# A change to a kernel

A Trainium2 kernel in raw Bass. Each change is traced through the code before it is run; then its result is given, and at the end why.

## The inputs

The reference program's inputs, by name, type and shape:

~~~text
x: float32 [3125, 48]
src: int32 [53125]
dst: int32 [53125]
edge_attr_40: float32 [53125, 40]
edge_weight: float32 [53125]
node_type_119: int32 [3125]
node_vec: float32 [3125]
L0_gnn_timestep: float32 [1]
L0_gnn_Wtm: float32 [128, 128]
L0_gnn_btm: float32 [128]
L0_gnn_W_in: float32 [48, 144]
L0_gnn_b_in: float32 [144]
L0_gnn_g_in: float32 [144]
L0_gnn_be_in: float32 [144]
L0_gnn_Wt1: float32 [128, 432]
L0_gnn_bt1: float32 [432]
L0_gnn_Wc1: float32 [144, 432]
L0_gnn_bc1: float32 [432]
L0_gnn_g1: float32 [432]
L0_gnn_be1: float32 [432]
L0_gnn_Wt2: float32 [128, 144]
L0_gnn_bt2: float32 [144]
L0_gnn_Wc2: float32 [432, 144]
L0_gnn_bc2: float32 [144]
L0_gnn_g2: float32 [144]
L0_gnn_be2: float32 [144]
L0_gnn_W_out: float32 [144, 48]
L0_gnn_b_out: float32 [48]
L0_gnn_g_out: float32 [48]
L0_gnn_be_out: float32 [48]
L1_gnn_W_self1: float32 [48, 48]
L1_gnn_W_neigh1: float32 [48, 48]
L1_gnn_b1: float32 [48]
L1_gnn_W_self2: float32 [48, 48]
L1_gnn_W_neigh2: float32 [48, 48]
L1_gnn_b2: float32 [48]
L3_gnn_W1: float32 [48, 40]
L3_gnn_b1: float32 [48]
L3_gnn_W2: float32 [48, 48]
L3_gnn_b2: float32 [48]
L3_gnn_emb: float32 [119, 32]
L3_gnn_adaptW: float32 [32, 32]
L3_gnn_gamma: float32 [48]
L3_gnn_beta: float32 [48]
~~~

## The kernel

This version passes the check below. Parts that the changes do not touch are left out, as marked.

~~~python
from contextlib import ExitStack
import numpy as np
import concourse.bass as bass
from concourse import mybir
F32 = mybir.dt.float32
F16 = mybir.dt.float16
I32 = mybir.dt.int32
ALU = mybir.AluOpType
ACT = mybir.ActivationFunctionType
AX = mybir.AxisListType.X
N, E, C, RBF, NEL, GD = 3125, 53125, 48, 40, 119, 32
P = 128
NT = -(-N // P)
NP = NT * P
TAIL = N - (NT - 1) * P
C3, C9 = 3 * C, 9 * C
C2P = 2 * C
EPS = 1e-5
LOW = 4096.0
WIN = 16
NWIN = -(-N // WIN)
NC = NWIN * WIN
CODE = 64
WCH = 4
NCHUNK = 4 * (-(-E // 512))
EP = NCHUNK * P
NB = NCHUNK // 4
QT = [6, 6, 6, 7]
QCOL = [0, 768, 1536, 2304]
QW = [768, 768, 768, NC - 2304]
QMAX = max(QW)
SW = 7 * P
M2, M3 = 4, 2
R2, R3 = C9 // M2, C3 // M3
# ... lines 35 to 42 stand in the diff
    return a, b, float(2 * np.pi - a - b)
def build(nc, d, out):
    with ExitStack() as ctx:
# ... lines 46 to 49 left out
        adj = sb("adj", [P, NT, NC], F16)
        big = sb("big", [P, 3600], F32)
        H = sb("H", [P, 7200], F16)
        S = sb("S", [P, 3, SW], F32)
        X = sb("X", [P, NT, C], F32)
        dinv_q = sb("dinv_q", [P, QMAX], F32)
        wreg = sb("wreg", [P, 1296], F32)
        bnst = sb("bnst", [P, M2, 8, 6], F32)
        mv = sb("mv", [P, M2, 2], F32)
        dinv = sb("dinv", [P, NT], F32)
        rdeg = sb("rdeg", [P, NT], F32)
        nvec = sb("nvec", [P, NT], F32)
        rtot = sb("rtot", [P, NT], F32)
        stat = sb("stat", [P, 2, NT], F32)
        sq = sb("sq", [P, C3], F32)
        comb = sb("comb", [P, C], F32)
        pidx = sb("pidx", [P, 1], F32)
        half = sb("half", [P, 1], F32)
        cols = sb("cols", [P, 31], F32)
# ... lines 69 to 72 left out
        ps = ctx.enter_context(nc.psum_tensor("ps", [P, 8, 512], F32))
        G_d = nc.dram_tensor("gate_edges", [NB, P, 4 * C], F32, kind="Internal").ap()
        E1_d = nc.dram_tensor("emb_src_edges", [NB, P, 4 * GD], F32, kind="Internal").ap()
        TN1_d = nc.dram_tensor("emb_nodes", [NP, GD], F32, kind="Internal").ap()
        HV_d = nc.dram_tensor("hv_nodes", [NP, HROW], F32, kind="Internal").ap()
# ... lines 78 to 83 stand in the diff
        hT = big[:, 1200:2400].rearrange("p (t f) -> p t f", f=C)
# ... lines 85 to 90 stand in the diff
        rst = big[:, 0:M2 * QMAX].rearrange("p (m w) -> p m w", w=QMAX)
        Sflat = S[:, :, :].rearrange("p a b -> p (a b)")
# ... lines 93 to 101 stand in the diff
        embT = wreg[0:GD, 704:704 + NEL]
        adaT = wreg[0:GD, 824:824 + GD]
# ... lines 104 to 133 left out
        cmp_w = Hf[0:104, 2320:2320 + NWIN * 4].rearrange("p (g w) -> p g w", g=4)
        attr = Sflat[0:RBF, 0:1024].rearrange("p (b e) -> p b e", b=2)
# ... lines 136 to 164 stand in the diff
                      ("bc2", M3), ("bt2", M3), ("g2", M3), ("be2", M3), ("tstep", 1)):
            CB[nm] = (at, w)
            at += w
        def col(nm, rows=P):
            a, w = CB[nm]
            return cols[0:rows, a:a + w]
        names = """in_small in_edges in_types in_x in_cw tables_tt tables_T t_onehot t_mm t_evac tn_stored
# ... lines 172 to 179 left out
            bn_mm bn_cent bn_sq bn_aff
# ... lines 181 to 188 stand in the diff
                self.eng, self.sem, self.n = eng, semaphore, 0
# ... lines 190 to 197 left out
        GROUPS = [1, 3, 3, 1, 1, 1, 1, 1]
        UNIT0 = [4 * sum(GROUPS[:i]) for i in range(9)]
        NODE_ORDER = {3: 0, 4: 1, 5: 2, 6: 3, 7: 4}
        FLIPS = [(x, list(range(y, min(y + 4, x + 1)))) for x in range(NT) for y in range(0, x + 1, 4)]
# ... lines 202 to 208 stand in the diff
                eng.wait_ge(s["n1_done"], sum(QT[:q + 1]))
# ... lines 210 to 213 left out
        def bc(ap, n):
            return ap.broadcast_to(n)
# ... lines 216 to 222 left out
        for nm, r in (("bc1", R2), ("bt1", R2), ("g1", R2), ("be1", R2),
                      ("bc2", R3), ("bt2", R3), ("g2", R3), ("be2", R3)):
            small.append((col(nm, r), d[nm]))
        @block.sync
        def _(sp):
# ... lines 228 to 237 left out
            sp.wait_ge(s["padz"], 1)
            def load_attr(b, par):
                sp.wait_ge(s["silu_done"], b + 1)
                sp.dma_start(attr[:, par, :], d["edge_attr"][:, bass.ds(b * 512, 512)]).then_inc(s[f"attr_in{par}"], 16)
            def store_gate(b, par):
                sp.wait_ge(s["g_evac"], b + 3)
                sp.dma_start(G_d[bass.ds(b, 1), :, :].rearrange("o p f -> (o p) f"), gst[:, par, :]).then_inc(s[f"gstored{par}"], 16)
            load_attr(0, 0)
# ... lines 246 to 252 stand in the diff
                sp.dma_start(o, i).then_inc(s["w0_in"], 16)
            with sp.Fori(0, NB // 2 - 1) as i:
# ... lines 255 to 318 left out
            sp.dma_start(lcw, d["edge_weight"]).then_inc(s["late_in"], 16)
            for q in range(4):
                sp.wait_ge(s["hv_ready"], q + 1)
                t0, t1 = 6 * q, 6 * q + QT[q]
                sp.dma_start(HV_d[P * t0:P * t1, 0:C].rearrange("(t p) f -> p t f", p=P), hT[:, t0:t1, :]).then_inc(s["hv_stored"], 16)
            sp.wait_ge(s["e1_st0"], 16 * NB)
            sp.wait_ge(s["e1_st1"], 16 * NB)
            def load_late(b, par):
# ... lines 327 to 341 stand in the diff
            step = Chain(pool, s["pool_step"])
            g.iota(pidx[:, :], [[0, 1]], base=0, channel_multiplier=1, allow_small_or_imprecise_dtypes=True).then_inc(s["consts"], 1)
            g.iota(iota16, [[1, P]], base=0, channel_multiplier=0, allow_small_or_imprecise_dtypes=True).then_inc(s["consts"], 1)
            g.iota(iota_w, [[CODE, NT], [1, WIN]], base=0, channel_multiplier=0, allow_small_or_imprecise_dtypes=True).then_inc(s["consts"], 1)
            g.memset(ones16, 1.0).then_inc(s["ones_ready"], 1)
            g.iota(wtab, [[WIN, NWIN]], base=0, channel_multiplier=0, allow_small_or_imprecise_dtypes=True).then_inc(s["consts"], 1)
            pool.wait_ge(s["consts"], 4)
# ... lines 349 to 360 left out
                pool.sem_inc(s["pool_passed"], 1)
                g.tensor_scalar(key[:, slot, 1, :, :], key[:, slot, 1, :, :], float(WIN), -1.0, ALU.min, ALU.max).then_inc(s["pool_step"], 1)
# ... lines 363 to 374 left out
                    pool.sem_inc(s["pool_passed"], 1)
# ... lines 376 to 382 left out
            def gather_batch(i, par, more=True):
                b = i * 2 + par
                pool.wait_ge(s[f"e1_in{par}"], i * 16 + 16)
                pool.sem_inc(s["pool_passed"], 1)
                first = isinstance(b, int) and b == 0
# ... lines 388 to 400 left out
                gather_batch(i, 1)
# ... lines 402 to 421 stand in the diff
            step = Chain(dve, s["dve_step"])
            dve.sem_inc(s["onehots_built"], 3)
            dve.sem_inc(s["g_evac"], 2)
            step(v.memset(w1t[:, C:P], 0.0))
            dve.wait_ge(s["consts"], 2)
# ... lines 427 to 476 left out
            def cutoff(wd, k, r, m, act_at):
# ... lines 478 to 486 left out
                step(v.tensor_scalar(r, r, 1.0, None, ALU.add))
# ... lines 488 to 499 stand in the diff
                v.tensor_copy(tn[:, 8 * j:8 * j + n, 0:2 * GD], ps[:, 4 + j, 0:64 * n].rearrange("p (t f) -> p t f", f=64)).then_inc(s["t_evac"], 1)
            def window_onehots(pair, slot, half_):
# ... lines 502 to 504 left out
                dve.wait_ge(s["win_done"], w + 1)
                for k in range(WCH):
                    v.tensor_scalar(mov[:, par, k, :], iota_w, key[:, slot, 0, half_, k:k + 1], None, ALU.is_equal)
                    last = v.tensor_scalar(sta[:, par, k, :], iota16, key[:, slot, 2, half_, k:k + 1], None, ALU.is_equal)
# ... lines 509 to 528 left out
            def sqrt_of(a, n, rows=P, meanwhile=()):
                nsq[0] += 1
                v.tensor_copy(sq[0:rows, 0:n], a).then_inc(s["var_ready"], 1)
# ... lines 532 to 538 stand in the diff
                out_h, tmp = out_h[:, t0:t1, :], tmp[:, t0:t1, :]
                mean, var = stat[:, 0, t0:t1], stat[:, 1, t0:t1]
                step(v.tensor_reduce(mean, src, AX, ALU.add))
                step(v.tensor_scalar(mean, mean, 1.0 / C, None, ALU.mult))
                step(v.tensor_tensor(out_h, src, bc(mean.unsqueeze(2), [P, n, C]), ALU.subtract))
                step(v.tensor_tensor(tmp, out_h, out_h, ALU.mult))
                step(v.tensor_reduce(var, tmp, AX, ALU.add))
                step(v.tensor_scalar(var, var, 1.0 / C, EPS, ALU.mult, ALU.add))
                sqrt_of(var, n, meanwhile=meanwhile)
                step(v.reciprocal(var, sq[:, 0:n]))
                scale = bc(var.unsqueeze(2), [P, n, C])
                if positive:
                    step(v.scalar_tensor_tensor(out_h, out_h, 0.0, scale, ALU.max, ALU.mult))
                else:
                    step(v.tensor_tensor(out_h, out_h, scale, ALU.mult))
# ... lines 554 to 592 left out
            def diagonal(op):
                for t in range(NT):
                    wd = min(P, NC - P * t)
                    i = v.tensor_tensor(adj[0:wd, t, P * t:P * t + wd], adj[0:wd, t, P * t:P * t + wd], ident16[0:wd, 0:wd], op)
                return i
# ... lines 598 to 606 left out
            def split(val, hview, scale=None, rest=None, relu=False, meanwhile=None):
                k = nsplit[0] = nsplit[0] + NPART
                k -= NPART
                rest = val if rest is None else rest
                def scaled(n):
                    if n == NPART:
                        return
                    a_, b_ = PARTS[n]
                    x_ = val[:, a_:b_, :]
                    if scale is None:
                        dve.sem_inc(s["h_scaled"], 1)
                    elif relu:
                        v.scalar_tensor_tensor(x_, x_, 0.0, bc(scale[:, a_:b_].unsqueeze(2), list(x_.shape)), ALU.max, ALU.mult).then_inc(s["h_scaled"], 1)
                    else:
                        v.tensor_tensor(x_, x_, bc(scale[:, a_:b_].unsqueeze(2), list(x_.shape)), ALU.mult).then_inc(s["h_scaled"], 1)
                scaled(0)
                for n, (a_, b_) in enumerate(PARTS):
                    scaled(n + 1)
                    if n == 0 and meanwhile is not None:
                        meanwhile()
                    if scale is not None:
                        dve.wait_ge(s["h_scaled"], k + n + 1)
                    dve.wait_ge(s["h_hi"], k + n + 1)
                    grouped = "p t (g f) -> p t g f"
                    v.tensor_tensor(rest[:, a_:b_, :].rearrange(grouped, f=C), val[:, a_:b_, :].rearrange(grouped, f=C), hview[:, a_:b_, :, 0, :],
                                    ALU.subtract).then_inc(s["h_res"], 1)
# ... lines 633 to 651 left out
            v.tensor_scalar(wreg[0:C2P, 0:C3], wreg[0:C2P, 0:C3], half[0:C2P, 0:1], None, ALU.mult).then_inc(s["w1_ready"], 1)
# ... lines 653 to 662 left out
            v.tensor_scalar(wreg[0:C2P, :], wreg[0:C2P, :], half[0:C2P, 0:1], None, ALU.mult).then_inc(s["w1_ready"], 1)
# ... lines 664 to 690 left out
            def fold(i, rows, m, F, gc, bc_, win):
# ... lines 692 to 713 left out
                dst = bigC3 if F == C3 else hA
# ... lines 715 to 724 left out
            ins.then_inc(s["w1_ready"], 1)
# ... lines 726 to 729 left out
# ... lines 730 to 741 stand in the diff
                step(v.tensor_tensor(hY[:, t0:t0 + n, :], hY[:, t0:t0 + n, :], bc(wreg[:, C3:C3 + C].unsqueeze(1), [P, n, C]), ALU.add))
            node_quarters(3, out_conv)
            dve.wait_ge(s["ident_in"], 16)
            diagonal(ALU.subtract).then_inc(s["adj_noi"], 1)
# ... lines 746 to 753 left out
            dve.sem_inc(s["w1_ready"], 1)
# ... lines 755 to 764 left out
            def sage(dst, relu):
                def fn(p_, t0, n):
                    a = hT[:, t0:t0 + n, :]
                    step(v.tensor_tensor(a, p_, bc(rdeg[:, t0:t0 + n].unsqueeze(2), [P, n, C]), ALU.mult))
                    step(v.tensor_tensor(a, a, hY[:, t0:t0 + n, :], ALU.add))
                    if relu:
                        step(v.tensor_scalar(dst[:, t0:t0 + n, :], a, 0.0, None, ALU.max))
                    else:
                        step(v.tensor_tensor(dst[:, t0:t0 + n, :], dst[:, t0:t0 + n, :], a, ALU.add))
# ... lines 774 to 781 left out
            def sage_end(p_, t0, n):
# ... lines 783 to 789 stand in the diff
                if not ys:
                    continue
                n, wx = len(ys), min(P, NC - P * x)
                src_ = ps[:, 4 + k % 4, 0:n * 64].bitcast(F16).rearrange("p (j c) -> p j c", j=n)[:, :, 0:wx]
# ... lines 794 to 864 stand in the diff
            act.sem_inc(s["silu_done"], 2)
            act.sem_inc(s["win_evac"], 2)
# ... lines 867 to 902 left out
            def sqrt_served(n, rows=P):
                nsq[0] += 1
                act.wait_ge(s["var_ready"], nsq[0])
                a.activation(sq[0:rows, 0:n], sq[0:rows, 0:n], ACT.Sqrt).then_inc(s["std_ready"], 1)
# ... lines 907 to 910 left out
            def split(val, hview, rest=None):
                k = nsplit[0]
                nsplit[0] += NPART
                rest = val if rest is None else rest
                def high(n):
                    if n == NPART:
                        return
                    a_, b_ = PARTS[n]
                    act.wait_ge(s["h_scaled"], k + n + 1)
                    a.activation(hview[:, a_:b_, :, 0, :], val[:, a_:b_, :].rearrange("p t (g f) -> p t g f", f=C), ACT.Copy).then_inc(s["h_hi"], 1)
                high(0)
                for n, (a_, b_) in enumerate(PARTS):
# ... lines 923 to 936 stand in the diff
            def bn_square(k, val, out_sq):
                for n, (a_, b_) in enumerate(PARTS):
                    act.wait_ge(s["bn_cent"], NPART * k + n + 1)
                    a.activation(out_sq[:, a_:b_, :], val[:, a_:b_, :], ACT.Square).then_inc(s["bn_sq"], 1)
                sqrt_served(val.shape[2])
            def relu_blocks(i, rows, m, bias):
                for q in range(4):
                    hw = QW[q] // 2
# ... lines 945 to 966 left out
            act.wait_ge(s["w1_ready"], 4)
# ... lines 968 to 971 left out
            evac_quarters(4)
            split(hA, H1, hT)
# ... lines 974 to 1012 stand in the diff
            for k in range(4):
                ins = mm(ps[0:1, 3, 0:NWIN], ones1[0:104, :], cmp_w[:, k, :], start=(k == 0), stop=(k == 3))
# ... lines 1015 to 1017 left out
            mm(ps[:, 0, 0:1], wtm, tw[:, 4:5], start=True, stop=True).then_inc(s["t_mm1"], 1)
# ... lines 1019 to 1198 left out
            feature_conv(1, R2, M2, wreg[:, :].rearrange("p (g f) -> p g f", g=3))
# ... lines 1200 to 1212 stand in the diff
                    spmm(i, q, 0, H1, (lambda: node_tiles(i, q - 1, wv)) if q else None)
                    if q == 0 and meanwhile is not None:
                        meanwhile()
                node_tiles(i, 3, wv)
# ... lines 1217 to 1243 left out
            for k, (x, ys) in enumerate(FLIPS):
# ... lines 1245 to 1251 left out
                for j, y in enumerate(ys):
                    if y != x:
                        nc.tensor.transpose(cols_[:, P * j:P * j + P], adj[:, x, P * y:P * y + P], id16)
                    ins = nc.tensor.transpose(rows_[0:wx, P * j:P * j + P], adj[:, y, P * x:P * x + wx], id16)
# ... lines 1256 to 1283 stand in the diff
    from concourse.bass_utils import run_bass_kernel_spmd as _run
    def arr(name):
        return np.asarray(x[name])
    def by_chunk(a, fill):
        full = np.full(EP, fill, a.dtype)
        full[:E] = a
        return np.ascontiguousarray(full.reshape(NCHUNK, P).T)
    def by_tile(a):
        full = np.zeros(NP, a.dtype)
# ... lines 1293 to 1304 left out
    ins = {
        "x": xp, "src": by_chunk(arr("src"), NP - 1), "dst": by_chunk(arr("dst"), NP - 1),
        "edge_attr": attr, "edge_weight": by_chunk(arr("edge_weight"), 0.0),
        "node_type": types, "node_vec": by_tile(arr("node_vec")),
        "freq": np.concatenate([freqs, freqs]), "timestep": arr(L0 + "timestep"),
        "Wtm": arr(L0 + "Wtm"), "btm": arr(L0 + "btm"), "W_in": arr(L0 + "W_in"), "b_in": arr(L0 + "b_in"),
# ... lines 1311 to 1319 left out
    for nm in ("bc1", "bt1", "g1", "be1"):
        ins[nm] = by_block(arr(L0 + nm), M2)
    for nm in ("bc2", "bt2", "g2", "be2"):
        ins[nm] = by_block(arr(L0 + nm), M3)
# ... lines 1324 to 1333 left out
~~~

## The check

Each version is built for the chip and then run in the instruction-level simulator with its race detector on. The run must end, and the outputs must be finite and agree with the reference within bounds. A version can fail by a data race, a semaphore race, a deadlock, NaN or inf, wrong values, a read of memory that it has not written, or a refusal by the build. The simulator fills memory that was never written with NaN and refuses most reads of bytes that still belong to an earlier tile.

## Change 1, to the kernel above

~~~diff
--- before.py
+++ after.py
@@ -35,8 +35,15 @@
 HALF = NC // 2
 SC = 7
 SCW = NC // SC
-HROW = C + GD + 2
+HROW = C + GD
 CA = C + 1
+SA = 4
+SB = NC // SA
+SH = SB // 2
+FG = 3
+FW = C // FG
+NTB = -(-SB // P)
+LB = 4
 def two_pi_parts():
     a = 6.28125
     b = float(np.float32(2 * np.pi - a))
@@ -78,6 +85,9 @@
         DI_d = nc.dram_tensor("dinv_row", [NP], F32, kind="Internal").ap()
         R2_d = nc.dram_tensor("relu2", [R2, M2, NC], F32, kind="Internal").ap()
         R3_d = nc.dram_tensor("relu3", [R3, M3, NC], F32, kind="Internal").ap()
+        XQ_d = nc.dram_tensor("x_nodes", [NTB * P * SA, C], F32, kind="Internal").ap()
+        HQ_d = nc.dram_tensor("h_nodes", [NTB * P * SA, C], F32, kind="Internal").ap()
+        TQ_d = nc.dram_tensor("tot_nodes", [NTB * P * SA], F32, kind="Internal").ap()
         ID_d = nc.dram_tensor("identity", [P, P], F16, kind="Internal").ap()
         bigC3 = big[:, :].rearrange("p (t f) -> p t f", f=C3)
         hA = big[:, 0:1200].rearrange("p (t f) -> p t f", f=C)
@@ -85,6 +95,8 @@
         hY = big[:, 2400:3600].rearrange("p (t f) -> p t f", f=C)
         H1 = H[:, 0:2400].rearrange("p (t g h f) -> p t g h f", g=1, h=2, f=C)
         H3 = H[:, :].rearrange("p (t g h f) -> p t g h f", g=3, h=2, f=C)
+        H98 = H[:, 0:NT * (C2P + 2)].rearrange("p (t m) -> p t m", m=C2P + 2)
+        H1n = H98[:, :, 0:C2P].rearrange("p t (g h f) -> p t g h f", g=1, f=C)
         Hf = H[:, :].bitcast(F32)
         HfC3 = Hf.rearrange("p (t f) -> p t f", f=C3)
         Hf1 = Hf[:, 0:1200].rearrange("p (t f) -> p t f", f=C)
@@ -93,9 +105,7 @@
         early = adj[:, :, :].rearrange("p a b -> p (a b)").bitcast(F32)
         typ = early[:, 0:NP].bitcast(I32)
         onehot_t = early[:, NP:2 * NP]
-        tn = early[:, 2 * NP:2 * NP + NT * 66].rearrange("p (t f) -> p t f", f=66)
-        nv_hi = early[:, 2 * NP + NT * 66:2 * NP + NT * 67].bitcast(F16)[:, 0:NT]
-        nv_lo = early[:, 2 * NP + NT * 67:2 * NP + NT * 68].bitcast(F16)[:, 0:NT]
+        tn = early[:, 2 * NP:2 * NP + NT * 64].rearrange("p (t f) -> p t f", f=64)
         wtm = wreg[:, 0:128]
         wt1 = wreg[:, 128:560]
         wt2 = wreg[:, 560:704]
@@ -136,29 +146,45 @@
         silu = Sflat[0:C + 1, 1024:2048].rearrange("p (b e) -> p b e", b=2)
         ones16 = dinv_q[:, 200:201].bitcast(F16)
         af = adj[:, :, :].rearrange("p a b -> p (a b)").bitcast(F32)
-        iota_n = adj[:, 0, :]
-        ohn = adj[:, 1:9, :].rearrange("p (b k) n -> p b k n", b=2)
-        o0 = 9 * NC // 2
-        ldst = Hf[:, 1200:1200 + NCHUNK].bitcast(I32)
-        lsrc_i = Hf[:, 1200 + NCHUNK:1200 + 2 * NCHUNK].bitcast(I32)
-        lsrc = Hf[:, 1200 + 2 * NCHUNK:1200 + 3 * NCHUNK]
-        lcw = Hf[:, 1200 + 3 * NCHUNK:1200 + 4 * NCHUNK]
-        cw_t = (Hf[:, 1200 + 4 * NCHUNK:1200 + 5 * NCHUNK], big[:, 2400:2400 + NCHUNK], big[:, 2400 + NCHUNK:2400 + 2 * NCHUNK])
-        o1 = o0
+        late0 = 1232
+        ldst = Hf[:, late0:late0 + NCHUNK].bitcast(I32)
+        lsrc_i = Hf[:, late0 + NCHUNK:late0 + 2 * NCHUNK].bitcast(I32)
+        lsrc = Hf[:, late0 + 2 * NCHUNK:late0 + 3 * NCHUNK]
+        lcw = Hf[:, late0 + 3 * NCHUNK:late0 + 4 * NCHUNK]
+        cw_t = (Hf[:, late0 + 4 * NCHUNK:late0 + 5 * NCHUNK], big[:, 2400:2400 + NCHUNK], big[:, 2400 + NCHUNK:2400 + 2 * NCHUNK])
+        lsa = dinv_q[:, 0:NCHUNK]
+        lsi = dinv_q[:, NCHUNK:2 * NCHUNK].bitcast(I32)
+        comb98 = wreg[0:C2P + 2, 416:416 + CA]
+        o1 = 0
         def late(words):
             nonlocal o1
             o1 += words
             return af[:, o1 - words:o1]
-        lg = late(8 * C).rearrange("p (b k f) -> p b k f", b=2, k=4)
-        le = late(8 * GD).rearrange("p (b k f) -> p b k f", b=2, k=4)
-        lh = late(8 * HROW).rearrange("p (b k f) -> p b k f", b=2, k=4)
-        ldot = late(8 * GD).rearrange("p (b k f) -> p b k f", b=2, k=4)
-        la = late(8).rearrange("p (b k) -> p b k", b=2)
-        lm = late(8 * C).rearrange("p (b k f) -> p b k f", b=2, k=4)
-        lmh = late(8 * CA).bitcast(F16).rearrange("p (b k h f) -> p b k h f", b=2, k=4, h=2)
-        lix = late(8).bitcast(I32).rearrange("p (b k) -> p b k", b=2)
-        aggS = late(NP)
-        combA = wreg[0:2 * CA, 0:CA]
+        iota_b = late(SB // 2).bitcast(F16)
+        amask = late(NCHUNK * SA // 2).bitcast(F16).rearrange("p (c a) -> p c a", a=SA)
+        ohn = late(LB * 4 * SB // 2).bitcast(F16).rearrange("p (b k n) -> p b k n", b=LB, k=4)
+        mst = late(LB * 4 * SA * C).bitcast(F16).rearrange("p (b k m a) -> p b k m a", b=LB, k=4, a=SA)
+        hl = late(LB * 4 * C).bitcast(F16).rearrange("p (b k m) -> p b k m", b=LB, k=4)
+        lg = late(LB * 4 * C).rearrange("p (b k f) -> p b k f", b=LB, k=4)
+        le = late(LB * 4 * GD).rearrange("p (b k f) -> p b k f", b=LB, k=4)
+        lh = late(LB * 4 * HROW).rearrange("p (b k f) -> p b k f", b=LB, k=4)
+        ldot = late(LB * 4 * GD).rearrange("p (b k f) -> p b k f", b=LB, k=4)
+        la = late(LB * 4).rearrange("p (b k) -> p b k", b=LB)
+        lm = late(LB * 4 * C).rearrange("p (b k f) -> p b k f", b=LB, k=4)
+        aggS = late(FG * SB).rearrange("p (g n) -> p g n", g=FG)
+        combG = late(FG * SA * C).rearrange("p (g a f) -> p g a f", g=FG, a=SA)
+        combT = late(FG * SA * C).rearrange("p (g a f) -> p g a f", g=FG, a=SA)
+        NQ = NTB * SA
+        xq = late(NQ * C).rearrange("p (t f) -> p t f", f=C)
+        hq = late(NQ * C).rearrange("p (t f) -> p t f", f=C)
+        eq = late(NQ * C).rearrange("p (t f) -> p t f", f=C)
+        wq = late(NQ * C).rearrange("p (t f) -> p t f", f=C)
+        totq = late(NQ)
+        statq = late(2 * NQ).rearrange("p (a t) -> p a t", a=2)
+        pa_col, pf_col, ph_col, tmp_col = (cols[:, k:k + 1] for k in range(4))
+        int_col = cols[:, 4:5].bitcast(I32)
+        int_src = cols[:, 5:6].bitcast(I32)
+        t98 = cols[0:C2P + 2, 6:7]
         CB = {}
         at = 0
         for nm, w in (("btm", 1), ("freq", 1), ("bc1", M2), ("bt1", M2), ("g1", M2), ("be1", M2),
@@ -181,8 +207,8 @@
             w0_in w1_in w1_ready w2_in w3_in w4_in w6_in fold_t fold_mm fold_w ring0 ring1 ring2 ring3
             cv_done cv_evac tr_done tr_evac self_done self_evac
             ident_ready ident_kept ident_in flip_done flip_evac flip_cols adj_i adj_noi adj_t e1_in0 e1_in1 e1_got0 e1_got1 e1_st0 e1_st1
-            hv_ready hv_stored late_in l_in0 l_in1 l_got0 l_got1 l_msg l_hi l_res l_lo l_oh l_mm
-            agg_evac agg_mm out_ready out_done padz""".split()
+            hv_ready hv_stored late_in l_in0 l_in1 l_in2 l_in3 l_got0 l_got1 l_got2 l_got3 l_msg l_hi l_lo l_oh l_sc l_mm
+            mask_ready late_step xq_kept xq_in agg_even agg_odd agg_mm out_ready out_done padz""".split()
         s = {n: sem(n) for n in names}
         class Chain:
             def __init__(self, eng, semaphore):
@@ -202,7 +228,7 @@
         FLIP_COLS = [sum(any(y != x for y in ys) for x, ys in FLIPS[:k + 1]) for k in range(len(FLIPS))]
         PARTS = [(t, min(t + 5, NT)) for t in range(0, NT, 5)]
         NPART = len(PARTS)
-        ENDS = [(0, 10, 7), (10, 20, 0), (20, NT, 1)]
+        ENDS = [(0, 2, 6, 1), (2, 4, 0, 2), (4, NTB, 1, 2)]
         FE0 = {1: 0, 2: 4 * 2 * M2}
         def quarter_used(eng, i, q):
             if i == 0:
@@ -246,7 +272,7 @@
             load_attr(1, 1)
             sp.wait_ge(s["t_evac"], 4)
             sp.dma_start(TN1_d.rearrange("(t p) f -> p t f", p=P), tn[:, :, 0:GD]).then_inc(s["tn_stored"], 16)
-            sp.dma_start(HV_d[:, C:HROW].rearrange("(t p) f -> p t f", p=P), tn[:, :, GD:2 * GD + 2]).then_inc(s["tn_stored"], 16)
+            sp.dma_start(HV_d[:, C:HROW].rearrange("(t p) f -> p t f", p=P), tn[:, :, GD:2 * GD]).then_inc(s["tn_stored"], 16)
             w = wreg
             for o, i in ((w[0:C, 0:C3], d["W_in"]), (w[C:C2P, 0:C3], d["W_in"]), (w[:, C3:2 * C3], pb("b_in")),
                          (w[:, 2 * C3:3 * C3], pb("g_in")), (w[:, 3 * C3:4 * C3], pb("be_in"))):
@@ -327,15 +353,30 @@
                 sp.wait_ge(s["l_msg"], b + 1)
                 sp.dma_start(lg[:, par, :, :].rearrange("p k f -> p (k f)"), G_d[bass.ds(b, 1), :, :].rearrange("o p f -> (o p) f")).then_inc(s[f"l_in{par}"], 16)
                 sp.dma_start(le[:, par, :, :].rearrange("p k f -> p (k f)"), E1_d[bass.ds(b, 1), :, :].rearrange("o p f -> (o p) f")).then_inc(s[f"l_in{par}"], 16)
-            with sp.Fori(0, NB // 2) as i:
-                load_late(i * 2, 0)
-                load_late(i * 2 + 1, 1)
-            for j, (t0, t1, _bank) in enumerate(ENDS):
+            for b in range(LB):
+                load_late(b, b)
+            sp.dma_start(XQ_d[0:NP, :].rearrange("(t p) f -> p t f", p=P), X[:, :, :]).then_inc(s["xq_kept"], 16)
+            sp.dma_start(HQ_d[0:NP, :].rearrange("(t p) f -> p t f", p=P), hA).then_inc(s["xq_kept"], 16)
+            sp.dma_start(TQ_d[0:NP].rearrange("(t p) -> p t", p=P), rtot[:, :], allow_slow_non_contiguous=True).then_inc(s["xq_kept"], 16)
+            with sp.Fori(1, NB // LB) as i:
+                for par in range(LB):
+                    load_late(i * LB + par, par)
+            sp.wait_ge(s["xq_kept"], 48)
+            for o, i in ((xq, XQ_d), (hq, HQ_d)):
+                sp.dma_start(o.rearrange("p (t a) f -> p t (a f)", a=SA), i.rearrange("(t p a) f -> p t (a f)", p=P, a=SA)).then_inc(s["xq_in"], 16)
+            sp.dma_start(totq.rearrange("p (t a) -> p t a", a=SA), TQ_d.rearrange("(t p a) -> p t a", p=P, a=SA)).then_inc(s["xq_in"], 16)
+            def rows_of(t, parts):
+                return out[P * SA * t:P * SA * t + SA * parts, :].rearrange("(p a) f -> p (a f)", a=SA)
+            for j, (t0, t1, _bank, _step) in enumerate(ENDS):
                 sp.wait_ge(s["out_ready"], j + 1)
-                full = min(t1, NT - 1)
-                sp.dma_start(out[P * t0:P * full, :].rearrange("(t p) f -> p t f", p=P), X[:, t0:full, :]).then_inc(s["out_done"], 16)
-            sp.dma_start(out[P * (NT - 1):N, :], X[0:TAIL, NT - 1, :]).then_inc(s["out_done"], 16)
-            sp.wait_ge(s["out_done"], 16 * (len(ENDS) + 1))
+                for t in range(t0, t1):
+                    n = min(P, (N - P * SA * t) // SA)
+                    sp.dma_start(rows_of(t, n), xq[0:n, SA * t:SA * t + SA, :].rearrange("p a f -> p (a f)")).then_inc(s["out_done"], 16)
+            whole = (N // SA) * SA
+            pw = (whole - P * SA * (NTB - 1)) // SA
+            sp.dma_start(out[whole:N, :].rearrange("(o a) f -> o (a f)", o=1),
+                         xq[pw:pw + 1, SA * (NTB - 1):SA * (NTB - 1) + N - whole, :].rearrange("p a f -> p (a f)")).then_inc(s["out_done"], 16)
+            sp.wait_ge(s["out_done"], 16 * (NTB + 1))
         @block.gpsimd
         def _(pool):
             g = nc.gpsimd
@@ -402,20 +443,21 @@
             gather_batch(NB // 2 - 1, 0, more=False)
             gather_batch(NB // 2 - 1, 1, more=False)
             pool.wait_ge(s["spmm_done"], UNIT0[8])
-            g.iota(iota_n, [[1, NC]], base=-(NC // 2), channel_multiplier=0, allow_small_or_imprecise_dtypes=True).then_inc(s["consts"], 1)
+            g.iota(iota_b, [[1, SB]], base=0, channel_multiplier=0, allow_small_or_imprecise_dtypes=True).then_inc(s["consts"], 1)
+            g.iota(combG, [[-FW, FG], [0, SA], [1, C]], base=0, channel_multiplier=0, allow_small_or_imprecise_dtypes=True)
+            g.iota(combT, [[0, FG], [1, SA], [0, C]], base=0, channel_multiplier=0, allow_small_or_imprecise_dtypes=True).then_inc(s["consts"], 1)
+            pool.wait_ge(s["late_step"], 1)
+            for a_ in range(SA):
+                ins = g.tensor_scalar(amask[:, :, a_], lsa, float(a_), None, ALU.is_equal)
+            ins.then_inc(s["mask_ready"], 1)
             pool.wait_ge(s["hv_stored"], 64)
             pool.wait_ge(s["late_in"], 48)
-            def gather_dst(b, par):
-                pool.wait_ge(s["l_hi"], b + 1)
-                g.tensor_copy(lix[:, par, :], ldst[:, bass.ds(b * 4, 4)]).then_inc(s["pool_step"], 1)
-                pool.wait_ge(s["pool_step"], b + (NWIN + 1))
-                pool.sem_inc(s["pool_passed"], 1)
+            for b in range(NB):
+                pool.wait_ge(s["l_msg"], b + 1)
                 for k in range(4):
-                    g.indirect_dma_start(out=lh[:, par, k, :], out_offset=None, in_=HV_d,
-                                         in_offset=bass.IndirectOffsetOnAxis(ap=lix[:, par, k:k + 1], axis=0)).then_inc(s[f"l_got{par}"], 16)
-            with pool.Fori(0, NB // 2) as i:
-                gather_dst(i * 2, 0)
-                gather_dst(i * 2 + 1, 1)
+                    c = b * 4 + k
+                    g.indirect_dma_start(out=lh[:, b % LB, k, :], out_offset=None, in_=HV_d,
+                                         in_offset=bass.IndirectOffsetOnAxis(ap=ldst[:, c:c + 1], axis=0)).then_inc(s[f"l_got{b % LB}"], 16)
         @block.vector
         def _(dve):
             v = nc.vector
@@ -488,12 +530,6 @@
                 step(v.tensor_tensor(wd, r, m, ALU.mult))
             cutoff(cw, Sflat[:, 0:NCHUNK], Sflat[:, NCHUNK:2 * NCHUNK], Sflat[:, 2 * NCHUNK:3 * NCHUNK], 2)
             v.memset(silu[:, :, :], 1.0).then_inc(s["padz"], 1)
-            step(v.tensor_copy(nv_hi, nvec[:, :]))
-            step(v.tensor_tensor(tn[:, :, 2 * GD + 1], nvec[:, :], nv_hi, ALU.subtract))
-            step(v.tensor_scalar(tn[:, :, 2 * GD + 1], tn[:, :, 2 * GD + 1], LOW, None, ALU.mult))
-            v.tensor_copy(nv_lo, tn[:, :, 2 * GD + 1])
-            step(v.tensor_copy(tn[:, :, 2 * GD], nv_hi))
-            step(v.tensor_copy(tn[:, :, 2 * GD + 1], nv_lo))
             for j in range(4):
                 n = min(8, NT - 8 * j)
                 dve.wait_ge(s["t_mm"], j + 1)
@@ -532,7 +568,7 @@
                 for b in meanwhile:
                     gate_out(b, b % 2, b // 2)
                 dve.wait_ge(s["std_ready"], nsq[0])
-            def layernorm(out_h, tmp, positive=True, src=None, meanwhile=(), tiles=(0, NT)):
+            def layernorm(out_h, tmp, positive=True, src=None, meanwhile=(), tiles=(0, NT), stat=stat):
                 t0, t1 = tiles
                 n = t1 - t0
                 src = (X[:, :, :] if src is None else src)[:, t0:t1, :]
@@ -730,12 +766,12 @@
             split(hA, H1, dinv)
             step(v.memset(wreg[:, 288:416], 1.0))
             v.memset(Sflat[:, :], 0.0).then_inc(s["w1_ready"], 1)
-            def node_quarters(i, fn):
+            def node_quarters(i, fn, width=C):
                 for q in range(4):
                     k = 4 * NODE_ORDER[i] + q
                     dve.wait_ge(s["nq_done"], k + 1)
                     n, t0 = QT[q], 6 * q
-                    fn(ps[:, 4 + q % 2, 0:n * C].rearrange("p (t f) -> p t f", f=C), t0, n)
+                    fn(ps[:, 4 + q % 2, 0:n * width].rearrange("p (t f) -> p t f", f=width), t0, n)
                     dve.sem_inc(s["nq_evac"], 1)
             def out_conv(p_, t0, n):
                 step(v.tensor_tensor(hY[:, t0:t0 + n, :], p_, bc(dinv[:, t0:t0 + n].unsqueeze(2), [P, n, C]), ALU.mult))
@@ -783,7 +819,14 @@
                 sage(X, False)(p_, t0, n)
                 layernorm(hA, hT, tiles=(t0, t0 + n))
             node_quarters(5, sage_end)
-            split(hA, H1, dinv)
+            step(v.tensor_copy(H98[:, :, C2P], nvec[:, :]))
+            step(v.tensor_tensor(stat[:, 0, :], nvec[:, :], H98[:, :, C2P], ALU.subtract))
+            v.tensor_scalar(H98[:, :, C2P + 1], stat[:, 0, :], LOW, None, ALU.mult)
+            split(hA, H1n, dinv, rest=hT)
+            step(v.tensor_scalar(t98, pidx[0:C2P + 2, :], float(C2P + 1), 1.0 / LOW, ALU.is_equal, ALU.mult))
+            step(v.tensor_scalar(comb98[:, C:CA], pidx[0:C2P + 2, :], float(C2P), None, ALU.is_equal))
+            step(v.tensor_tensor(comb98[:, C:CA], comb98[:, C:CA], t98, ALU.add))
+            v.tensor_copy(comb98[:, 0:C], comb[0:C2P + 2, :]).then_inc(s["w1_ready"], 1)
             for k, (x, ys) in enumerate(FLIPS):
                 dve.wait_ge(s["flip_done"], k + 1)
                 ys = [y for y in ys if y != x]
@@ -794,71 +837,104 @@
                 v.tensor_copy(adj[:, ys[0]:ys[0] + n, P * x:P * x + wx], src_).then_inc(s["flip_cols"], 1)
             dve.wait_ge(s["flip_cols"], FLIP_COLS[-1])
             dve.wait_ge(s["flip_evac"], len(FLIPS))
-            diagonal(ALU.add).then_inc(s["adj_t"], 1)
-            def light(dst, add):
-                def fn(p_, t0, n):
-                    a = hT[:, t0:t0 + n, :]
-                    step(v.tensor_tensor(a, p_, bc(dinv[:, t0:t0 + n].unsqueeze(2), [P, n, C]), ALU.mult))
-                    if add:
-                        step(v.tensor_tensor(dst[:, t0:t0 + n, :], dst[:, t0:t0 + n, :], a, ALU.add))
-                    else:
-                        step(v.tensor_copy(dst[:, t0:t0 + n, :], a))
-                return fn
-            node_quarters(6, light(hA, False))
-            split(hA, H1, dinv)
+            dve.sem_inc(s["adj_t"], 1)
+            def light_first(p_, t0, n):
+                a, scale = hT[:, t0:t0 + n, :], bc(dinv[:, t0:t0 + n].unsqueeze(2), [P, n, C])
+                v.tensor_copy(rtot[:, t0:t0 + n], p_[:, :, C])
+                step(v.tensor_tensor(a, p_[:, :, 0:C], hA[:, t0:t0 + n, :], ALU.add))
+                step(v.tensor_tensor(hA[:, t0:t0 + n, :], a, scale, ALU.mult))
+            def light_second(p_, t0, n):
+                a, scale = hT[:, t0:t0 + n, :], bc(dinv[:, t0:t0 + n].unsqueeze(2), [P, n, C])
+                step(v.tensor_tensor(a, p_, hA[:, t0:t0 + n, :], ALU.add))
+                step(v.tensor_tensor(a, a, scale, ALU.mult))
+                step(v.tensor_tensor(X[:, t0:t0 + n, :], X[:, t0:t0 + n, :], a, ALU.add))
+            node_quarters(6, light_first, CA)
+            split(hA, H1, dinv, rest=hT)
             dve.wait_ge(s["late_in"], 48)
+            step(v.tensor_scalar(lsi, lsrc_i, SA - 1, None, ALU.bitwise_and))
+            v.tensor_copy(lsa, lsi).then_inc(s["late_step"], 1)
             cutoff(lcw, *cw_t, 3)
-            step(v.tensor_copy(lsrc, lsrc_i))
-            step(v.tensor_scalar(lsrc, lsrc, float(-(NC // 2)), None, ALU.add))
-            step(v.scalar_tensor_tensor(combA, wreg[0:2 * CA, 288 + CA:288 + 2 * CA], 1.0 / LOW, wreg[0:2 * CA, 288:288 + CA], ALU.mult, ALU.add))
+            step(v.tensor_scalar(lsi, lsrc_i, 2, None, ALU.arith_shift_right))
+            step(v.tensor_copy(lsrc, lsi))
+            step(v.tensor_scalar(rdeg[:, :], nvec[:, :], LOW, None, ALU.mult))
+            step(v.tensor_copy(int_src, pidx[:, :]))
+            step(v.tensor_scalar(int_col, int_src, SA - 1, None, ALU.bitwise_and))
+            step(v.tensor_copy(pa_col, int_col))
+            step(v.tensor_scalar(int_col, int_src, 2, FW - 1, ALU.arith_shift_right, ALU.bitwise_and))
+            step(v.tensor_copy(pf_col, int_col))
+            step(v.tensor_scalar(int_col, int_src, 6, None, ALU.arith_shift_right))
+            step(v.tensor_copy(ph_col, int_col))
+            step(v.tensor_scalar(ph_col, ph_col, 1.0 / LOW - 1.0, 1.0, ALU.mult, ALU.add))
             def light_end(p_, t0, n):
-                light(X, True)(p_, t0, n)
+                light_second(p_, t0, n)
                 layernorm(hA, hT, tiles=(t0, t0 + n))
-                v.tensor_tensor(hT[:, t0:t0 + n, :], hA[:, t0:t0 + n, :], bc(nvec[:, t0:t0 + n].unsqueeze(2), [P, n, C]), ALU.mult).then_inc(s["hv_ready"], 1)
+                v.tensor_tensor(hT[:, t0:t0 + n, :], hA[:, t0:t0 + n, :], bc(rdeg[:, t0:t0 + n].unsqueeze(2), [P, n, C]), ALU.mult).then_inc(s["hv_ready"], 1)
             node_quarters(7, light_end)
-            dve.wait_ge(s["consts"], 5)
-            v.memset(aggS[0:2 * CA, NC:NP], 0.0)
-            dve.sem_inc(s["l_msg"], 2)
-            dve.sem_inc(s["l_res"], 2)
+            dve.wait_ge(s["consts"], 6)
+            dve.wait_ge(s["mask_ready"], 1)
+            dve.sem_inc(s["l_msg"], LB)
+            dve.sem_inc(s["l_sc"], LB)
             base = step.n
-            def message(b, par):
-                dve.wait_ge(s[f"l_in{par}"], (b - par) * 16 + 32)
-                dve.wait_ge(s[f"l_got{par}"], (b - par) * 32 + 64)
+            def one_hot(b, par, k):
+                return v.tensor_scalar(ohn[:, par, k, :], iota_b, lsrc[:, bass.ds(b * 4 + k, 1)], None, ALU.is_equal)
+            def spread(b, par):
+                dve.wait_ge(s["l_lo"], b + 1)
+                v.tensor_tensor(mst[:, par, :, :, :], bc(hl[:, par, :, :].unsqueeze(3), [P, 4, C2P, SA]),
+                                bc(amask[:, bass.ds(b * 4, 4), :].unsqueeze(2), [P, 4, C2P, SA]), ALU.mult).then_inc(s["l_sc"], 1)
+            def message(b, par, before=True):
+                dve.wait_ge(s[f"l_in{par}"], (b - par) * 8 + 32)
+                dve.wait_ge(s[f"l_got{par}"], (b - par) * 16 + 64)
                 n0 = b * 4 + base
                 v.tensor_tensor(ldot[:, par, :, :], le[:, par, :, :], lh[:, par, :, C:C + GD], ALU.mult).then_inc(s["dve_step"], 1)
                 dve.wait_ge(s["l_mm"], b + 1)
-                v.tensor_scalar(ohn[:, par, 0, :], iota_n, lsrc[:, bass.ds(b * 4, 1)], None, ALU.is_equal)
+                one_hot(b, par, 0)
                 dve.wait_ge(s["dve_step"], n0 + 1)
                 v.tensor_reduce(la[:, par, :], ldot[:, par, :, :], AX, ALU.add).then_inc(s["dve_step"], 1)
-                v.tensor_scalar(ohn[:, par, 1, :], iota_n, lsrc[:, bass.ds(b * 4 + 1, 1)], None, ALU.is_equal)
+                one_hot(b, par, 1)
                 dve.wait_ge(s["dve_step"], n0 + 2)
                 v.tensor_tensor(la[:, par, :], la[:, par, :], lcw[:, bass.ds(b * 4, 4)], ALU.mult).then_inc(s["dve_step"], 1)
+                one_hot(b, par, 2)
                 dve.wait_ge(s["dve_step"], n0 + 3)
                 v.tensor_tensor(lm[:, par, :, :], lg[:, par, :, :], bc(la[:, par, :].unsqueeze(2), [P, 4, C]), ALU.add).then_inc(s["dve_step"], 1)
+                one_hot(b, par, 3).then_inc(s["l_oh"], 1)
                 dve.wait_ge(s["dve_step"], n0 + 4)
                 v.tensor_tensor(lm[:, par, :, :], lm[:, par, :, :], lh[:, par, :, 0:C], ALU.mult).then_inc(s["l_msg"], 1)
-                v.tensor_scalar(ohn[:, par, 2, :], iota_n, lsrc[:, bass.ds(b * 4 + 2, 1)], None, ALU.is_equal)
-                dve.wait_ge(s["l_hi"], b + 3)
-                v.tensor_tensor(lm[:, par, :, :], lm[:, par, :, :], lmh[:, par, :, 0, 0:C], ALU.subtract).then_inc(s["l_res"], 1)
-                v.tensor_scalar(ohn[:, par, 3, :], iota_n, lsrc[:, bass.ds(b * 4 + 3, 1)], None, ALU.is_equal).then_inc(s["l_oh"], 1)
-            with dve.Fori(0, NB // 2) as i:
-                message(i * 2, 0)
-                message(i * 2 + 1, 1)
+                if before:
+                    spread(b - 1, (par - 1) % LB)
+                dve.wait_ge(s["l_hi"], b + 1)
+                parts = hl[:, par, :, :].rearrange("p k (g h f) -> p (k g) h f", h=2, f=FW)
+                v.scalar_tensor_tensor(parts[:, :, 1, :], parts[:, :, 0, :], -LOW, lm[:, par, :, :].rearrange("p k (g f) -> p (k g) f", f=FW),
+                                       ALU.mult, ALU.add).then_inc(s["l_lo"], 1)
+            for par in range(LB):
+                message(par, par, par > 0)
+            with dve.Fori(1, NB // LB) as i:
+                for par in range(LB):
+                    message(i * LB + par, par)
+            spread(NB - 1, LB - 1)
             step.n = base + 4 * NB
+            step(v.tensor_scalar(combG, combG, pf_col, ph_col, ALU.is_equal, ALU.mult))
+            step(v.tensor_scalar(combT, combT, pa_col, None, ALU.is_equal))
+            step(v.tensor_tensor(combG, combG, combT, ALU.mult))
+            dve.wait_ge(s["xq_in"], 48)
+            step(v.tensor_scalar(totq, totq, 1e-8, None, ALU.max))
+            step(v.reciprocal(totq, totq))
             dve.wait_ge(s["w6_in"], 32)
-            for j, (t0, t1, bank) in enumerate(ENDS):
-                n = t1 - t0
+            dve.wait_ge(s["l_mm"], NB + LB)
+            for g_ in range(FG):
+                v.tensor_copy(aggS[:, g_, SH:SB], ps[:, 2 * g_ + 1, 0:SH]).then_inc(s["agg_odd"], 1)
+            for j, (t0, t1, bank, stride) in enumerate(ENDS):
+                n, q0, q1 = SA * (t1 - t0), SA * t0, SA * t1
                 dve.wait_ge(s["agg_mm"], j + 1)
-                agg = ps[:, bank, 0:n * CA].rearrange("p (t f) -> p t f", f=CA)
-                tot, x_, y_ = rtot[:, t0:t1], hT[:, t0:t1, :], hY[:, t0:t1, :]
-                step(v.tensor_scalar(tot, agg[:, :, C], 1e-8, None, ALU.max))
-                step(v.reciprocal(tot, tot))
-                step(v.tensor_tensor(x_, agg[:, :, 0:C], bc(tot.unsqueeze(2), [P, n, C]), ALU.mult))
-                step(v.tensor_tensor(x_, x_, hA[:, t0:t1, :], ALU.add))
-                layernorm(hY, hA, positive=False, src=hT, tiles=(t0, t1))
+                x_, y_ = eq[:, q0:q1, :], wq[:, q0:q1, :]
+                for t in range(t0, t1):
+                    ins = v.tensor_tensor(eq[:, SA * t:SA * t + SA, :], ps[:, bank + stride * (t - t0), 0:SA * C].rearrange("p (a f) -> p a f", f=C),
+                                          bc(totq[:, SA * t:SA * t + SA].unsqueeze(2), [P, SA, C]), ALU.mult)
+                step(ins)
+                step(v.tensor_tensor(x_, x_, hq[:, q0:q1, :], ALU.add))
+                layernorm(wq, hq, positive=False, src=eq, tiles=(q0, q1), stat=statq)
                 step(v.tensor_tensor(y_, y_, bc(wreg[:, 512:512 + C].unsqueeze(1), [P, n, C]), ALU.mult))
                 step(v.tensor_tensor(y_, y_, bc(wreg[:, 512 + C:512 + 2 * C].unsqueeze(1), [P, n, C]), ALU.add))
-                v.tensor_tensor(X[:, t0:t1, :], X[:, t0:t1, :], y_, ALU.add).then_inc(s["out_ready"], 1)
+                v.tensor_tensor(xq[:, q0:q1, :], xq[:, q0:q1, :], y_, ALU.add).then_inc(s["out_ready"], 1)
         @block.scalar
         def _(act):
             a = nc.scalar
@@ -923,14 +999,14 @@
                     high(n + 1)
                     act.wait_ge(s["h_res"], k + n + 1)
                     a.activation(hview[:, a_:b_, :, 1, :], rest[:, a_:b_, :].rearrange("p t (g f) -> p t g f", f=C), ACT.Copy, scale=LOW).then_inc(s["h_ready"], 1)
-            def evac_quarters(i, serve=None):
+            def evac_quarters(i, serve=None, rows=C2P):
                 for q in range(4):
                     u = UNIT0[i] + q
                     act.wait_ge(s["spmm_done"], u + 1)
                     if q >= 2:
                         quarter_used(act, i, q - 2)
                     bank, hw = 2 * (u % 2), QW[q] // 2
-                    a.activation(S[0:C2P, q % 2, 0:QW[q]].rearrange("p (c w) -> p c w", c=2), ps[0:C2P, bank:bank + 2, 0:hw],
+                    a.activation(S[0:rows, q % 2, 0:QW[q]].rearrange("p (c w) -> p c w", c=2), ps[0:rows, bank:bank + 2, 0:hw],
                                  ACT.Copy).then_inc(s["spmm_evac"], 1)
                     if serve and q:
                         serve(QT[q - 1])
@@ -974,39 +1050,36 @@
             sqrt_served(NT)
             evac_quarters(5, sqrt_served)
             sqrt_served(QT[3])
-            split(hA, H1)
+            split(hA, H1n, hT)
             for k, (x, ys) in enumerate(FLIPS):
                 act.wait_ge(s["flip_done"], k + 1)
                 wx = min(P, NC - P * x)
                 w = min(P * len(ys), NC - P * ys[0])
                 a.activation(adj[0:wx, x, P * ys[0]:P * ys[0] + w], ps[0:wx, k % 4, 0:256].bitcast(F16)[:, 0:w],
                              ACT.Copy).then_inc(s["flip_evac"], 1)
-            evac_quarters(6)
-            split(hA, H1)
+            evac_quarters(6, rows=C2P + 2)
+            split(hA, H1, hT)
             act.wait_ge(s["cw_ready"], 2)
             a.activation(cw_t[1], cw_t[1], ACT.Sin).then_inc(s["t_emb"], 1)
             evac_quarters(7, sqrt_served)
             sqrt_served(QT[3])
-            act.sem_inc(s["l_hi"], 2)
-            def parts(b, par):
-                act.wait_ge(s["l_msg"], b + 3)
-                act.wait_ge(s["l_mm"], b + 1)
-                a.activation(lmh[:, par, :, :, C], lh[:, par, :, C + GD:HROW], ACT.Copy)
-                a.activation(lmh[:, par, :, 0, 0:C], lm[:, par, :, :], ACT.Copy).then_inc(s["l_hi"], 1)
-                act.wait_ge(s["l_res"], b + 3)
-                a.activation(lmh[:, par, :, 1, 0:C], lm[:, par, :, :], ACT.Copy, scale=LOW).then_inc(s["l_lo"], 1)
-            with act.Fori(0, NB // 2) as i:
-                parts(i * 2, 0)
-                parts(i * 2 + 1, 1)
-            act.wait_ge(s["l_mm"], NB + 2)
-            for c in range(SC):
-                a.activation(aggS[0:2 * CA, c * SCW:(c + 1) * SCW], ps[0:2 * CA, c, 0:SCW], ACT.Copy).then_inc(s["agg_evac"], 1)
-            for t0, t1, _bank in ENDS:
-                sqrt_served(t1 - t0)
+            def high_part(b, par):
+                act.wait_ge(s["l_msg"], b + LB + 1)
+                act.wait_ge(s["l_sc"], b + 1)
+                a.activation(hl[:, par, :, :].rearrange("p k (g h f) -> p (k g) h f", h=2, f=FW)[:, :, 0, :],
+                             lm[:, par, :, :].rearrange("p k (g f) -> p (k g) f", f=FW), ACT.Copy, scale=1.0 / LOW).then_inc(s["l_hi"], 1)
+            with act.Fori(0, NB // LB) as i:
+                for par in range(LB):
+                    high_part(i * LB + par, par)
+            act.wait_ge(s["l_mm"], NB + LB)
+            for g_ in range(FG):
+                a.activation(aggS[:, g_, 0:SH], ps[:, 2 * g_, 0:SH], ACT.Copy).then_inc(s["agg_even"], 1)
+            for t0, t1, _bank, _step in ENDS:
+                sqrt_served(SA * (t1 - t0))
         @block.tensor
         def _(pe):
             mm = nc.tensor.matmul
-            for nm, n in (("win_done", 2), ("gate_done", 2), ("l_mm", 2)):
+            for nm, n in (("win_done", 2), ("gate_done", 2), ("l_mm", LB)):
                 pe.sem_inc(s[nm], n)
             pe.wait_ge(s["c0_cmp"], 4)
             pe.wait_ge(s["ones_row"], 1)
@@ -1200,13 +1273,13 @@
             folded(1, R2, M2, C3)
             feature_conv(2, R3, M3, wreg[:, 720:1152].rearrange("p (g f) -> p g f", g=3))
             folded(2, R3, M3, C)
-            def node_tiles(i, q, wv):
+            def node_tiles(i, q, wv, rows=C2P, width=C):
                 k = 4 * NODE_ORDER[i] + q
                 pe.wait_ge(s["spmm_evac"], UNIT0[i] + q + 1)
                 if k >= 2:
                     pe.wait_ge(s["nq_evac"], k - 1)
                 for j in range(QT[q]):
-                    ins = mm(ps[:, 4 + q % 2, C * j:C * j + C], S[0:C2P, q % 2, P * j:P * j + P], wv, start=True, stop=True)
+                    ins = mm(ps[:, 4 + q % 2, width * j:width * j + width], S[0:rows, q % 2, P * j:P * j + P], wv, start=True, stop=True)
                 ins.then_inc(s["nq_done"], 1)
             def node_conv(i, wv, meanwhile=None):
                 for q in range(4):
@@ -1256,28 +1329,50 @@
                 ins.then_inc(s["flip_done"], 1)
             pe.wait_ge(s["flip_evac"], len(FLIPS))
             pe.wait_ge(s["adj_t"], 1)
-            node_conv(6, comb[0:C2P, :])
+            pe.wait_ge(s["w1_ready"], 6)
+            def spmm_with_tot(q, midway=None):
+                u = UNIT0[6] + q
+                pe.wait_ge(s["spmm_evac"], u - 1)
+                bank, hw = 2 * (u % 2), QW[q] // 2
+                for t in range(NT):
+                    if q == 0 and t % 5 == 0:
+                        pe.wait_ge(s["h_ready"], NPART * 6 + t // 5 + 1)
+                    if t == 10 and midway is not None:
+                        midway()
+                    for c in range(2):
+                        ins = mm(ps[0:C2P + 2, bank + c, 0:hw], H98[:, t, :], adj[:, t, QCOL[q] + c * hw:QCOL[q] + (c + 1) * hw],
+                                 start=(t == 0), stop=(t == NT - 1))
+                ins.then_inc(s["spmm_done"], 1)
+            for q in range(4):
+                spmm_with_tot(q, (lambda: node_tiles(6, q - 1, comb98, C2P + 2, CA)) if q else None)
+            node_tiles(6, 3, comb98, C2P + 2, CA)
             node_conv(7, comb[0:C2P, :])
-            def scatter(b, par, first, last):
+            def scatter(b, par, first=False, last=False):
                 pe.wait_ge(s["l_oh"], b + 1)
-                pe.wait_ge(s["l_lo"], b + 1)
+                pe.wait_ge(s["l_sc"], b + LB + 1)
                 for k in range(4):
-                    for c in range(SC):
-                        ins = mm(ps[0:2 * CA, c, 0:SCW], lmh[:, par, k, :, :].rearrange("p h f -> p (h f)"), ohn[:, par, k, c * SCW:(c + 1) * SCW],
-                                 start=(first and k == 0), stop=(last and k == 3))
+                    for g_ in range(FG):
+                        for c in range(2):
+                            ins = mm(ps[:, 2 * g_ + c, 0:SH], mst[:, par, k, 2 * FW * g_:2 * FW * (g_ + 1), :].rearrange("p m a -> p (m a)"), ohn[:, par, k, c * SH:(c + 1) * SH],
+                                     start=(first and k == 0), stop=(last and k == 3))
                 ins.then_inc(s["l_mm"], 1)
             pe.wait_ge(s["nq_evac"], 20)
-            scatter(0, 0, True, False)
-            scatter(1, 1, False, False)
-            with pe.Fori(1, NB // 2 - 1) as i:
-                scatter(i * 2, 0, False, False)
-                scatter(i * 2 + 1, 1, False, False)
-            scatter(NB - 2, 0, False, False)
-            scatter(NB - 1, 1, False, True)
-            for t0, t1, bank in ENDS:
+            for par in range(LB):
+                scatter(par, par, first=(par == 0))
+            with pe.Fori(1, NB // LB - 1) as i:
+                for par in range(LB):
+                    scatter(i * LB + par, par)
+            for par in range(LB):
+                scatter(NB - LB + par, par, last=(par == LB - 1))
+            for t0, t1, bank, stride in ENDS:
                 for t in range(t0, t1):
-                    pe.wait_ge(s["agg_evac"], -(-min(P * (t + 1), NC) // SCW))
-                    ins = mm(ps[:, bank, CA * (t - t0):CA * (t - t0) + CA], aggS[0:2 * CA, P * t:P * t + P], combA, start=True, stop=True)
+                    n = min(P, SB - P * t)
+                    for g_ in range(FG):
+                        pe.wait_ge(s["agg_even"], g_ + 1)
+                        if P * t + n > SH:
+                            pe.wait_ge(s["agg_odd"], g_ + 1)
+                        ins = mm(ps[0:n, bank + stride * (t - t0), 0:SA * C], aggS[:, g_, P * t:P * t + n],
+                                 combG[:, g_, :, :].rearrange("p a f -> p (a f)"), start=(g_ == 0), stop=(g_ == FG - 1))
                 ins.then_inc(s["agg_mm"], 1)
 def kernel(**x):
     import concourse.bacc as _bacc
~~~

### Trace

1. Hunks in order:
   - Constants: `SA=4`, `SB=784`, `SH=392`, `FG=3`, `FW=16`, `NTB=7`, `LB=4`, `HROW=80`.
   - DRAM: new `XQ_d`, `HQ_d`, `TQ_d`.
   - Views: `H98`, `H1n`, smaller `tn`, the late layout from `late0=1232`, `lsa`/`lsi` in `dinv_q`, `comb98` in `wreg`, scratch columns in `cols`.
   - Semaphores: four slots of `l_in`/`l_got`, plus `l_sc`, `mask_ready`, `late_step`, `xq_kept`, `xq_in`, `agg_even`, `agg_odd`. `ENDS` is changed.
   - SP: four late slots, spill and reload of X, hA and rtot, new output rows.
   - Pool: new iotas, `amask`, gathers straight from `ldst`.
   - DVE: vector columns in `H98`, `comb98`, `light_first`, `light_second`, new messages and ends.
   - ACT: scaled high parts and even evacuations.
   - PE: `spmm_with_tot`, scatter into banks 0 to 5, new end matmuls.

2. Does the late layout fit in `adj`? `af` has 25*3136/2 = 39200 words. The pieces through `lm` reach 15192, `aggS` 17544, `combG` and `combT` 18696, the four q-buffers 24072, and `totq` and `statq` 24156. It fits. `H98` takes 25*98/2 = 1225 words, below 1232, and the late arrays end at 3312 of 3600. `lsa` and `lsi` need 832 columns, exactly `QMAX`.

3. Can late data land in `adj` while conv 7 reads it? Pool waits for `spmm_done` at `UNIT0[8]`. SP waits for `l_msg`, which DVE raises only after `node_quarters(7)`. That closes these two writers.

4. Does the removed identity lose the self term? `split(..., rest=hT)` now leaves `hA = dinv*h` intact. `light_first` computes `(p+hA)*dinv`, and `light_second` does the same and adds it to X. The diagonal was subtracted before, so the algebra holds. ACT reads `hT` in both splits, matching DVE's `rest`.

5. Is the total column right? Rows 96 and 97 of the product carry nvec high and LOW-scaled low, and `comb98` column 48 weights them 1 and 1/LOW. `w1_ready` counts 4 at the `Sflat` memset (ACT's wait agrees), then 5, then 6, which PE awaits. Columns 0 to 47 copy `comb[0:98]`; the write of rows 96 and 97 of `comb` stands in omitted lines. PSUM width is 7*49 = 343, inside one bank. `S` was zeroed on all rows, so the padding is finite.

6. Is the high/low coding consistent? `rdeg = nvec*LOW` scales the message, high is `lm/LOW`, and low is `lm - LOW*high`. Partition p of a group holds a=p&3, f=(p>>2)&15, h=p>>6. `ph_col` is 1 for h=0 and 1/LOW for h=1. `combG` tests f-16g against `pf_col`. This matches the `(g h f)` order.

7. Do the slots rotate safely? Batch 0: `l_in0` reaches 32 and `l_got0` reaches 64. Batch 52 (par 0): 52*8+32 = 448 = 14*32, and 52*16+64 = 896 = 14*64. Batch 103 (par 3): 832 and 1664, 26 uses each. The gather for b waits `l_msg >= b+1`, which with the initial 4 means message b-4 is finished. `high_part(b)` waits `l_sc >= b+1`, so spread b-4 has finished. `spread(b)` runs in message b+1, after `l_mm >= b+1` was passed, so PE is done with b-4. PE waits `l_sc >= b+5`. Spread 103 follows the loop, so no cycle appears.

8. Do the end banks collide? The first end uses banks 6 and 7, which scatter leaves free. Its t=0 waits `agg_even` through 3. The second uses 0 and 2, evacuated by then. t=3 covers columns 384 to 511, so it waits `agg_odd` through 3 before the third end writes 1, 3 and 5. The `agg_odd` copies come before DVE waits on `agg_mm`, so no deadlock. The Trainium skill warns that two engines on one bank and quadrant collide; these waits keep them apart.

9. Are Pool's iotas ordered? `consts` goes 4, 5, 6; `combG` has no increment, but `combT` follows. Per the Trainium skill (GPSIMD Engine Reference), each core takes the next instruction after its share of the last, so `combT` complete on all cores covers `combG`. `mask_ready` likewise follows the last of four mask writes.

10. Who writes every byte the reload reads? `XQ_d` has `NTB*P*SA` = 7*128*4 = 3584 rows. The only store is `XQ_d[0:NP, :]`, rows 0 to 3199. `HQ_d[0:NP, :]` and `TQ_d[0:NP]` stop there too. The reload takes `i.rearrange("(t p a) f -> p t (a f)", p=P, a=SA)` over the whole tensor. Element (t,p,a) is row 512t+4p+a. t=0 reads 0 to 511, t=3 reads 1536 to 2047, both written. t=6 reads 3072 to 3583, so partitions 32 to 127 take 384 rows nobody wrote. `xq_kept >= 48` orders the stores but cannot fill those rows, and these tensors are new, so no omitted line names them.

11. Do the unwritten values stay idle? `totq` is processed whole by `max` and `reciprocal`. In the third end, tiles 4 to 6, DVE uses `ps[:, bank...]`, `totq`, `hq` and `xq` on all 128 partitions. By the code, `eq + hq`, the layernorm sums and the served Sqrt then take in these unwritten values on partitions 32 to 127 of t=6. The output DMA takes only 13 partitions of t=6 plus one tail row at partition 13, so `out` stays clean, but by the code the unwritten rows go through DMA, DVE and ACT. The old code kept its padding finite with `v.memset(aggS[0:2 * CA, NC:NP], 0.0)`; nothing equivalent covers the three tensors.

12. Do the output counts close? (3125-3072)//4 = 13 rows of four, whole = 3124, one row left; 8 DMAs match `16*(NTB+1)`.

13. Weighing: slots, banks and arithmetic close. The reload of rows 3200 to 3583 happens on every schedule, and it reads the NaN fill. The forecast is NaN on the way; the remaining doubt is whether the check looks at values that never reach `out`.

Verdict before the run: it produces NaN or inf (chance of passing: 35 in 100).

### Result

The version produced NaN or inf.

~~~text
NonfiniteError: x_nodes has 18432 nan elements, 10.714285714285714%
~~~

## Trying a fix

Step 10 found this fault: the 384 rows of x_nodes (`XQ_d`) that no store reaches hold 384*48 = 18432 elements, and 384/3584 is 10.714285714285714%. A repair must write those rows before the reload in all three tensors, because `HQ_d` and `TQ_d` have the same gap.

~~~diff
--- before.py
+++ after.py
@@ -359,8 +359,12 @@
             sp.dma_start(HQ_d[0:NP, :].rearrange("(t p) f -> p t f", p=P), hA).then_inc(s["xq_kept"], 16)
             sp.dma_start(TQ_d[0:NP].rearrange("(t p) -> p t", p=P), rtot[:, :], allow_slow_non_contiguous=True).then_inc(s["xq_kept"], 16)
+            NX = NTB * SA - NT
+            sp.dma_start(XQ_d[NP:NP + P * NX, :].rearrange("(t p) f -> p t f", p=P), X[:, 0:NX, :]).then_inc(s["xq_kept"], 16)
+            sp.dma_start(HQ_d[NP:NP + P * NX, :].rearrange("(t p) f -> p t f", p=P), hA[:, 0:NX, :]).then_inc(s["xq_kept"], 16)
+            sp.dma_start(TQ_d[NP:NP + P * NX].rearrange("(t p) -> p t", p=P), rtot[:, 0:NX], allow_slow_non_contiguous=True).then_inc(s["xq_kept"], 16)
             with sp.Fori(1, NB // LB) as i:
                 for par in range(LB):
                     load_late(i * LB + par, par)
-            sp.wait_ge(s["xq_kept"], 48)
+            sp.wait_ge(s["xq_kept"], 96)
             for o, i in ((xq, XQ_d), (hq, HQ_d)):
                 sp.dma_start(o.rearrange("p (t a) f -> p t (a f)", a=SA), i.rearrange("(t p a) f -> p t (a f)", p=P, a=SA)).then_inc(s["xq_in"], 16)
~~~

`NX` is 28 - 25 = 3 tiles, exactly rows 3200 to 3583. They receive finite copies of the first tiles, which never reach `out`. Six stores raise `xq_kept` to 96, and the wait now asks for all of them. The sources are not written again, and the stored ranges are disjoint, so no new race is seen. The remaining risk is a fault hidden behind this one, such as rows 96 and 97 of `comb` or the late arithmetic. Chance of passing: 73 in 100.

The patched version failed with a data race.

~~~text
RaceCondition: Single-core race (core 0)
READ(adj) without proper synchronization with prior op WRITE(adj) which is DVE instruction #3543, but this READ is only synchronized with DVE instructions through #3540.
Prior Instruction I-4331 : DVE TensorTensor wait:S[dve_step]>=657 out=[dt.float32@adj_set+17544:[[39200, 128], [1, 576]]] in=[dt.float32@adj_set+17544:[[39200, 128], [1, 576]], dt.float32@adj_set+18120:[[39200, 128], [1, 576]]] op=AluOpType.mult  update:S[dve_step]++1
Current Instruction I-11366 :  PE Matmult wait:S[agg_even]>=1 out=[dt.float32@ps_set+3072:[[4096, 128], [1, 192]]] in=[dt.float32@adj_set+17544:[[39200, 128], [1, 192]], dt.float32@adj_set+15192:[[39200, 128], [1, 128]]] start_tensor_calc=True stop_tensor_calc=False tile_size=(128, 128) tile_position=(0, 0) 
  Fi
~~~

### A second try, on top of the first

The first fault is gone; the run now reaches the end matmuls, and another fault shows. The prior write is DVE #3543 at `adj_set+17544`, the start of `combG` (`o1` is 17544 after `aggS`): the multiply of `combG` by `combT`. The PE matmul reads that address after waiting only for `agg_even` >= 1, which ACT raises. The DVE order known to PE ends at #3540, likely `spread(NB - 1, LB - 1)`, with three `combG`/`combT` steps behind it. For t=0 the `agg_odd` wait is skipped, since 128 is not above `SH`. The change built `combG` late on DVE and gave PE no wait for it. PE needs one DVE increment raised after the multiply. The first `agg_odd` copy follows it through the chained `totq` steps, so a wait before the loop covers every tile.

~~~diff
--- before.py
+++ after.py
@@ -1369,4 +1369,5 @@
             for par in range(LB):
                 scatter(NB - LB + par, par, last=(par == LB - 1))
+            pe.wait_ge(s["agg_odd"], 1)
             for t0, t1, bank, stride in ENDS:
                 for t in range(t0, t1):
~~~

The first `agg_odd` increment comes after the `combG` product and both `totq` steps, so every end matmul is ordered behind #3543. DVE reaches those copies with no wait on `agg_mm`, and the `xq_in` loads stand ahead of SP's `out_ready` waits, so no cycle is seen. No count changes. What remains is a further hidden fault in the end stage, in banks, values or the output rows, which has not yet run. Chance of passing: 77 in 100.

The patched version passed the check.

The pass and the second message confirm both repairs, though the patched version was not run on a chip. "gave PE no wait for it" is too broad: from t=3 on, `agg_odd` already covered `combG`. That #3540 is the last spread, and that `step` chains the copies behind the multiply, rest partly on left-out lines. The new wait adds order: tiles 0 to 2 now also wait for `xq_in`, `w6_in` and `totq`. A wait on an increment that the multiply itself raises would be narrower. That a repair must write the missing rows is too strict: loading only stored rows and filling the rest of the SBUF buffers with finite values would serve too.

## Why change 1 failed

Order was not at fault in the first case: SP waits for the stores before the reload. The deciding rule is the check's own, that memory never written holds NaN. Before the change nothing was reloaded in groups of `SA` rows; X and `hA` stayed in SBUF under the tiling that made them.

By the code, this fault alone would not harm a chip's result (not run). The DVE and ACT work on these rows stays within each row, and `out` takes only partitions 0 to 13 of t = 6. Only the checker objects.

The second fault is a real ordering gap. Engines run independently, so a read of another engine's write needs a wait on an increment raised after that write. `agg_even` comes from ACT, and its copies wait for PE's scatters, not for the DVE work after the last spread. Before the change PE read `combA`, which DVE built ahead of `node_quarters(7)`, and PE's wait on `nq_evac` covered it.

The trace in hindsight. The forecast was right. Step 10 decided it, and step 11 correctly followed the unwritten rows away from `out`. The result settles the doubt in step 13: the check objects to NaN that never reaches `out`.

The trace left one gap, and the first try's run showed it. Nothing in steps 8 or 9 asks whether PE's end matmuls wait for DVE's last write of `combG`; those of tiles 0 to 2 wait only on `agg_even`. The patched version puts a wait on `agg_odd` in front of them.

Step 5 rested on left-out lines for rows 96 and 97 of `comb`; the pass of the patched version gives no sign of a fault there.

To carry over. When data is spilled to DRAM and reloaded under another tiling, compare the rows the reload covers with the rows stored; rounding up to the new tile size can add rows nobody writes, even if the output never uses them. For each operand of an instruction, find the wait that covers its last write.
